# A change to a kernel

A Trainium2 kernel in raw Bass. Each change is traced through the code before it is run; then its result is given, and at the end why.

## The inputs

From the reference program:

~~~python
kernel_name = 'mk_lm_tower_d1_tok_ids512_r4_4382d6'
~~~

The reference program's inputs, by name, type and shape:

~~~text
x: int32 [2, 1024]
L0_tok_emb_weight: float32 [125, 128]
L0_tok_conv_weight: float32 [128, 1, 2]
L0_attn_w_qkv: float32 [1536, 128]
L0_attn_u_qkv: float32 [128]
L0_attn_sigma_qkv: float32 []
L0_attn_w_out: float32 [128, 512]
L0_attn_b_out: float32 [128]
L0_attn_u_out: float32 [512]
L0_attn_sigma_out: float32 []
L0_attn_temperature: float32 []
L0_ffn_controller: float32 [128, 16, 4]
L0_ffn_f1: float32 [128, 16, 4, 32]
L0_ffn_f2: float32 [16, 4, 32, 128]
~~~

## The kernel

This version passes the check below. Parts that the changes do not touch are left out, as marked.

~~~python
import numpy as np
from contextlib import ExitStack
import concourse.bass as bass
from concourse import mybir
F32 = mybir.dt.float32
F32R = mybir.dt.float32r
BF16 = mybir.dt.bfloat16
I32 = mybir.dt.int32
# ... lines 9 to 15 stand in the diff
H, DH = 8, 64
NT = SEQ // P
TILES = B * NT
# ... lines 19 to 22 left out
CW = 2 * P
HALF = SEQ // 2
GROUP = 16
ES = 64
F = 32
PAIRS = B * SEQ // (2 * GROUP)
GROUPS = 2 * PAIRS
PPT = PAIRS // TILES
NK = ES * F // P
QMAX = 127.0
ROUND = 12582912.0
NEG = -3.0e38
# ... lines 35 to 41 stand in the diff
            return ctx.enter_context(nc.sbuf_tensor(name, shape, dt))
        def sem(name):
# ... lines 44 to 49 stand in the diff
        ones = sb("ones", [P, P])
# ... lines 51 to 54 left out
        emb_sb = sb("emb_sb", [P, D])
        conv_sb = sb("conv_sb", [P, 2, D])
        quant = sb("quant", [P, 3 * D])
        table = sb("table", [P, 2, D])
        qs = sb("qs", [P, 8])
        wv_sb = sb("wv_sb", [P, H * DH])
        wo_sb = sb("wo_sb", [P, H // 2, D])
# ... lines 62 to 67 stand in the diff
        x2 = sb("x2", [P, TILES, D])
        x2t = sb("x2t", [P, B * SEQ])
        xt = sb("xt", [P, SEQ])
# ... lines 71 to 73 left out
        q_st = sb("q_st", [P, 2, SEQ], F32R)
        k_hi = sb("k_hi", [P, 2, SEQ], F32R)
        k_lo = sb("k_lo", [P, 2, SEQ], F32R)
        v_all = sb("v_all", [P, NT, H, P], F32R)
        v_slot = sb("v_slot", [P, 2, NT, P], F32R)
# ... lines 79 to 84 left out
        arena = sb("arena", [P, 8 * SEQ])
# ... lines 86 to 90 left out
        one_hot = [probs_flat[:, 2 * SEQ * b:2 * SEQ * b + SEQ + 1] for b in range(B)]
        x2_flat = x2[:, :, :].rearrange("p t d -> p (t d)")
        tok_sb = [x2_flat[:, SEQ * b:SEQ * (b + 1)].bitcast(I32) for b in range(B)]
# ... lines 94 to 104 stand in the diff
        o_pair = arena[:, 6 * SEQ:8 * SEQ].rearrange("p (s n) -> p s n", s=2)
        inter_p = arena[:, :].rearrange("p (j d) -> p j d", d=D)
        v_flat = v_all[:, :, :, :].rearrange("p t h c -> p (t h c)").bitcast(F32)
# ... lines 108 to 114 left out
        logits = arena[:, 0:SEQ]
        wait_passed = sem("wait_passed")
# ... lines 117 to 124 stand in the diff
        setup_pe = sem("setup_pe")
        setup_act = sem("setup_act")
        setup_pool = sem("setup_pool")
        one_hot_ready = sem("one_hot_ready")
        h_mm = sem("h_mm")
        h_ready = sem("h_ready")
# ... lines 131 to 137 left out
        xt_done = sem("xt_done")
# ... lines 139 to 144 stand in the diff
        work_mm = sem("work_mm")
        work_hi = sem("work_hi")
        work_read = sem("work_read")
# ... lines 148 to 183 left out
        N_CONST = 14
        def wait_apart(engine, semaphore, value):
            engine.wait_ge(semaphore, value)
            engine.sem_inc(wait_passed, 1)
# ... lines 188 to 194 stand in the diff
        LAST = {**SUM, (1, 3): "t0", (1, 5): "t1", (1, 7): "l0"}
        PAIR_WORK = [FIRST, MID, MID, SWITCH, AGAIN, MID, MID, LAST, {}]
# ... lines 197 to 207 stand in the diff
        def transposes_bank(t, a, drain):
            return 2 * (t - 1) + a if drain and t > 0 else TRANS + a
        def int_bank(c, q):
            return 4 * ((c + 1) % 2) + q
        def int_parts(c, q):
            experts = inter_t.rearrange("p j (u e) -> p e j u", u=2)
            return (experts[:, 16 * c + q:16 * c + 16:4, :, :],
# ... lines 215 to 221 stand in the diff
                self.index = p + i
                self.step0 = 2 * SPH * p + 2 * SPH * i
                self.chunk0 = 2 * CPH * p + 2 * CPH * i
                self.head_pair = p + i % 4
# ... lines 226 to 232 stand in the diff
                return self.use(*next(x for x in self.work if self.work[x] == kind))
            def high(self, k, t):
# ... lines 235 to 245 left out
        def _(pool):
# ... lines 247 to 267 left out
            pool.wait_ge(const_ready, count[0])
            const(pool.affine_select(out=quad[:, :], in_=quad[:, :], compare_op=ALU.is_ge, fill=0.0,
# ... lines 270 to 282 stand in the diff
                pool.tensor_tensor(rstd[:, tiles], rstd[:, tiles], powers[:, 0:tiles.stop - tiles.start], ALU.pow
# ... lines 284 to 286 left out
            pool.wait_ge(setup_dve, SETUP_RATIO)
            pool.tensor_tensor(norm_sb[:, 26:28], norm_sb[:, 24:26], powers[:, 2 * NT:2 * NT + 2],
                               ALU.pow).then_inc(setup_pool, 1)
            def add_bias(b):
# ... lines 291 to 298 stand in the diff
                pool.wait_ge(x2_done, 4 * j + 4)
                pool.tensor_copy(quarter(x2_hi, j), x2[:, 4 * j:4 * j + 4, :]).then_inc(x2_hi_done, 1)
# ... lines 301 to 317 left out
            def divide(pair):
                for k in range(2):
                    for t in range(SPH):
# ... lines 321 to 328 left out
                        if k == 1 and t < 2 and pair.i > 0:
# ... lines 330 to 332 left out
                            half = slice(t * HALF, (t + 1) * HALF)
                            pool.tensor_tensor(o_pair[:, 0, half], o_pair[:, 0, half], o_pair[:, 1, half],
                                               ALU.add).then_inc(o_summed, 1)
                        if (k, t) == (1, 4) and pair.i == 7:
                            pool.wait_ge(scores_ready, B * SPB - SPH)
# ... lines 338 to 343 stand in the diff
            pool.wait_ge(work_mm, Pair(7).use_of("l0"))
# ... lines 345 to 354 left out
        def _(sp):
            sp.dma_start(emb_sb[0:VOCAB, :], emb).then_inc(tables_loaded, 16)
# ... lines 357 to 363 stand in the diff
                             ).then_inc(w_loaded, 16)
            def head_part(k, which):
                rows = slice(DH * k, DH * (k + 1))
                for part in range(2):
                    half = slice(DH * part, DH * (part + 1))
                    for dst, w, low in ((q_st, 0, part), (k_hi, 1, 0), (k_lo, 1, 1)):
                        if w == which:
                            sp.dma_start(dst[half, k, :].bitcast(F32), pair_qk[rows, w, low, :]
                                         ).then_inc(qk_loaded[k], 16)
            def head_qk(k):
                head_part(k, 0)
                head_part(k, 1)
# ... lines 376 to 398 stand in the diff
                    sp.dma_start(o_pair[side, part, :], o_slot[DH * part:DH * (part + 1), k, :]
                                 ).then_inc(o_moved[k], 16)
# ... lines 401 to 415 stand in the diff
                    wait_apart(sp, work_mm, pair.use_of("k1"))
                    weights(pair.head_pair + 2)
                    wait_apart(sp, qk_split, 4 * pair.index + 4)
                    wait_apart(sp, scores_ready, pair.step0 + SPH)
# ... lines 420 to 433 left out
        def _(pe):
            def embed(c):
                b, bank = c // 2, c if c < 2 else WORK
                for t in range(4 * (c % 2), 4 * (c % 2) + 4):
                    dst = ps[:, bank, (t % 4) * P:(t % 4 + 1) * P]
                    pe.matmul(dst, one_hot[b][:, t * P:(t + 1) * P], table[:, 0, :], start=True, stop=False)
# ... lines 440 to 460 stand in the diff
                if t % 4 == 3:
# ... lines 462 to 492 stand in the diff
                own = t // 4
                for c in (1 - own, own):
                    bank = ps[:, SCORES + 2 * (t % 2) + c, :]
                    q = q_st[:, k, t * P:(t + 1) * P]
                    half = slice(c * HALF, (c + 1) * HALF)
# ... lines 498 to 502 left out
            def transposes(n, t, a, bank, begins):
# ... lines 504 to 508 left out
                for q in range(4):
                    col = (4 * a + q) * P
# ... lines 511 to 522 stand in the diff
                        ins = pe.matmul(ps[:, PV_BANK, 0:CW], v_slot[:, slot, jt, :], src[:, c_local % 2, jt, :],
                                        start=jt == 0 and src is pt_hi, stop=jt == NT - 1 and src is pt_lo)
                if quarter == 3:
                    ins.then_inc(pv_done, 1)
            def lagging(pair, k, t, drain=False):
                n = pair.step0 + k * SPH + t
                fresh = pair.i == 0 and k == 0
                tr = not (fresh and t < T_LAG) and not (drain and t >= T_LAG)
                late = t - PV_LAG - (t % 2 == 0)
                pv = not (fresh and late < 0) and not (drain and late >= 0)
# ... lines 533 to 550 stand in the diff
                    ins = pe.matmul(ps[u * ES:(u + 1) * ES, bank, :], ctrl_sb[:, :],
                                    x2_pairs[:, b * PAIRS // 2:(b + 1) * PAIRS // 2, u, :], start=True, stop=True)
                return ins
            def project_output(src, weights, c, bank):
                for j in range(4):
                    tile = 4 * c + j
                    ins = pe.matmul(ps[:, bank, j * P:(j + 1) * P], src[:, tile * P:(tile + 1) * P], weights,
                                    start=True, stop=True)
                return ins
            def work(pair, k, t):
# ... lines 561 to 578 stand in the diff
                    if kind[0] == "x":
                        pe.wait_ge(xhat_done, 2 * NT)
# ... lines 581 to 677 left out
            for i in range(TILES):
# ... lines 679 to 683 left out
                for j in range(PPT):
                    ins = pe.matmul(ps[32 * j:32 * (j + 1), i % 4, 0:D], perm[:, PPT * i + j, :],
                                    inter_p[:, PPT * i + j, :], start=True, stop=True, tile_position=(0, 32 * j))
# ... lines 687 to 718 stand in the diff
                if which == 0:
                    return act.activation(dst, ps[:, WORK, :], ACT.Copy, scale=q_scale)
                return act.activation(dst, ps[:, WORK, :], ACT.Copy)
# ... lines 722 to 744 stand in the diff
                    high_values(int(kind[1]), WORK).then_inc(work_hi, 1)
                elif kind[0] == "e":
                    tiles = slice(4 * int(kind[1]), 4 * int(kind[1]) + 4)
                    act.activation(h_sb[:, tiles, :], ps[:, WORK, :].rearrange("p (t d) -> p t d", d=D),
                                   ACT.Relu).then_inc(h_ready, 1)
# ... lines 750 to 781 left out
            def exponentials(pair, k, t):
                n = pair.step0 + k * SPH + t
                act.wait_ge(max_done, n + 1)
                if not (pair.i == 0 and k == 0 and t < 4):
                    act.wait_ge(pt_ready, 2 * n - 6)
                act.activation(probs[:, t % 4, :].rearrange("p (a c) -> p a c", a=2),
                               ps[:, SCORES + 2 * (t % 2):SCORES + 2 * (t % 2) + 2, :], ACT.Exp,
                               bias=neg_max[:, t % 4:t % 4 + 1],
                               accum_out=row_sum[:, t % 4:t % 4 + 1]).then_inc(exp_done, 1)
            def pair_steps(pair):
# ... lines 792 to 800 stand in the diff
                    act.wait_ge(taken_mm, i + 1)
                    act.activation(taken[:, :, 8 * i:8 * i + 8].rearrange("p e g -> p g e"),
                                   ps[:, TAKEN + i % 4, :].rearrange("p (g e) -> p g e", e=ES),
                                   ACT.Copy).then_inc(taken_done, 1)
# ... lines 805 to 811 stand in the diff
                               ).then_inc(x2t_done, 1)
# ... lines 813 to 828 left out
        def _(dve):
            count = [0]
            def link(ins):
                count[0] += 1
                ins.then_inc(setup_dve, 1)
                dve.wait_ge(setup_dve, count[0])
            link(dve.memset(qs[:, :], 0.0))
# ... lines 836 to 857 stand in the diff
                dve.memset(one_hot[b][:, 0:1], 0.0).then_inc(one_hot_ready, 1)
# ... lines 859 to 870 stand in the diff
                first, end = NORMS[g]
                for t in range(first, end):
                    dve.wait_ge(stat_done, TILES_BEFORE[g] + t - first + 1)
                    ins = dve.bn_aggr(mv[:, t, :], stats[:, t, :])
                ins.then_inc(setup_norm, 1)
                dve.wait_ge(setup_norm, g + 1)
                dve.tensor_scalar(rstd[:, first:end], mv[:, first:end, 1], EPS, None, ALU.add).then_inc(aggr_done, 1)
            def normalise_tile(t, dst, done):
                dve.tensor_scalar(dst, h_sb[:, t, :], mv[:, t, 0:1], rstd[:, t:t + 1],
                                  ALU.subtract, ALU.mult).then_inc(done, 1)
            for g in range(2):
                dve.wait_ge(h_ready, g + 1)
# ... lines 883 to 930 stand in the diff
            def break_ties(b, bank):
                return dve.tensor_tensor(of_batch(logit, b), ps[:, bank, :].rearrange("p (j t) -> p j t", t=GROUP),
                                         tie[:, :].unsqueeze(1).broadcast_to([P, PAIRS // 2, GROUP]), ALU.add)
            def largest(b):
                dve.tensor_reduce(of_batch(group_max, b), of_batch(logit, b), AXX, ALU.max).then_inc(choose, 1)
# ... lines 936 to 973 left out
            def work(pair, k, t):
# ... lines 975 to 977 left out
                if kind[0] == "s":
                    dve.wait_ge(work_mm, pair.use(k, t))
# ... lines 980 to 990 stand in the diff
                fresh = pair.i == 0 and k == 0
                if (fresh and t < T_LAG) or (drain and t >= T_LAG):
# ... lines 993 to 1005 left out
            def maxima(pair, k, t):
                n = pair.step0 + k * SPH + t
                dve.wait_ge(scores_ready, n + 1)
                dve.tensor_reduce(neg_max[:, t % 4:t % 4 + 1],
                                  ps[:, SCORES + 2 * (t % 2):SCORES + 2 * (t % 2) + 2, :].rearrange(
                                      "p a c -> p (a c)"), AXX, ALU.max, negate=True).then_inc(max_done, 1)
            def pair_steps(pair):
                for k in range(2):
                    for t in range(SPH):
                        maxima(pair, k, t)
# ... lines 1016 to 1021 stand in the diff
                        if pair.i == 0:
# ... lines 1023 to 1066 left out
                    dve.tensor_copy(*int_parts(c, q)).then_inc(int_right, 1)
# ... lines 1068 to 1076 stand in the diff
    import concourse.bacc as bacc
    from concourse.bass_utils import run_bass_kernel_spmd
    a = {k: np.asarray(v) for k, v in inputs.items()}
# ... lines 1080 to 1098 stand in the diff
        "b_out": a["L0_attn_b_out"].reshape(1, D),
        "controller": a["L0_ffn_controller"].reshape(D, ES),
# ... lines 1101 to 1113 left out
~~~

## The check

Each version is built for the chip and then run in the instruction-level simulator with its race detector on. The run must end, and the outputs must be finite and agree with the reference within bounds. A version can fail by a data race, a semaphore race, a deadlock, NaN or inf, wrong values, a read of memory that it has not written, or a refusal by the build. The simulator fills memory that was never written with NaN and refuses most reads of bytes that still belong to an earlier tile.

## Change 1, to the kernel above

~~~diff
--- before.py
+++ after.py
@@ -9,7 +9,6 @@
 ALU = mybir.AluOpType
 ACT = mybir.ActivationFunctionType
 AXX = mybir.AxisListType.X
-MAX_OVER_PARTITIONS = bass.bass_isa.ReduceOp.max
 P = 128
 B, SEQ, D = 2, 1024, 128
 VOCAB = 125
@@ -35,7 +34,7 @@
 EPS = 1e-5
 TIE = 1e-6 / (GROUP - 1)
 T_LAG, PV_LAG = 3, 5
-def layer_kernel(nc, tok, emb, conv, w_pairs, wv, wqkv_rows, u_qkv, wo_pairs, wo_twice, wo_rows, u_out,
+def layer_kernel(nc, tok, emb, conv, w_pairs, w_twice, wv, wqkv_rows, u_cols, wo_pairs, wo_twice, wo_rows,
                  sigma_qkv, sigma_out, temperature, b_out, controller, f1, f2, out):
     with ExitStack() as ctx:
         def sb(name, shape, dt=F32):
@@ -44,6 +43,7 @@
             return ctx.enter_context(nc.semaphore(name))
         ps = ctx.enter_context(nc.psum_tensor("ps", [P, 8, 512], F32))
         SCORES, TRANS, PV_BANK, WORK = 0, 4, 6, 7
+        top, v_ps, u2_ps, square_ps = ps[:, 2, 0:VOCAB], ps[:, 3, 0:13], ps[:, WORK, 0:5], ps[:, 3, 0:4]
         ident = sb("ident", [P, P])
         ident_b = sb("ident_b", [P, P], BF16)
         neg_diag = sb("neg_diag", [P, P], BF16)
@@ -62,6 +62,7 @@
         wo_last = sb("wo_last", [P, 2, D])
         sig = sb("sig", [P, 3])
         norm_sb = sb("norm_sb", [P, 32])
+        u_sb = sb("u_sb", [P, 1 + H // 2])
         w_slot = sb("w_slot", [P, 2, P])
         b_sb = sb("b_sb", [P, D])
         h_sb = sb("h_sb", [P, TILES, D])
@@ -94,11 +95,10 @@
         hidden = probs_flat[:, 0:2 * SEQ].rearrange("p (k g) -> p k g", g=GROUPS)
         result = probs_flat[:, 2 * SEQ:4 * SEQ].rearrange("p (t d) -> p t d", d=D)
         perm = x2t[:, :].rearrange("p (j t) -> p j t", t=2 * GROUP)
-        wu_sb = arena[:, 0:12 * P].rearrange("p (t d) -> p t d", d=D)
+        wt_sb = arena[:, 0:8 * P].rearrange("p (i w c) -> p i w c", w=2, c=P)
         wr_sb = arena[:, 12 * P:24 * P].rearrange("p (t d) -> p t d", d=D)
         wor_sb = arena[:, 24 * P:24 * P + H * DH]
-        wou_sb = arena[:, 28 * P:28 * P + H * DH]
-        uo_row, u_row = xt[:, 0:H * DH], xt[:, H * DH:H * DH + D]
+        twice_sb = arena[:, 28 * P:32 * P].rearrange("p (w k c) -> p w k c", w=2, k=2)
         x_hat = [arena[:, 4 * SEQ:5 * SEQ].rearrange("p (t d) -> p t d", d=D), x2[:, NT:TILES, :]]
         pair_qk = arena[:, 0:4 * SEQ].rearrange("p (w l n) -> p w l n", w=2, l=2)
         o_slot = arena[:, 4 * SEQ:6 * SEQ].rearrange("p (s n) -> p s n", s=2)
@@ -117,8 +117,11 @@
         const_ready = sem("const_ready")
         tok_loaded = [sem(f"tok_loaded{b}") for b in range(B)]
         tables_loaded = sem("tables_loaded")
-        wqkv_loaded = sem("wqkv_loaded")
-        wout_loaded = sem("wout_loaded")
+        wt_loaded = sem("wt_loaded")
+        proj_loaded = sem("proj_loaded")
+        twice_loaded = sem("twice_loaded")
+        rows_loaded = sem("rows_loaded")
+        sig_loaded = sem("sig_loaded")
         attn_loaded = sem("attn_loaded")
         ffn_loaded = sem("ffn_loaded")
         setup_dve = sem("setup_dve")
@@ -139,6 +142,9 @@
         v_mm = sem("v_mm")
         v_hi_done = sem("v_hi_done")
         v_lo_done = sem("v_lo_done")
+        first_mm = sem("first_mm")
+        first_hi = sem("first_hi")
+        first_lo = sem("first_lo")
         w_loaded = sem("w_loaded")
         qk_loaded = [sem(f"qk_loaded{i}") for i in range(2)]
         vs_loaded = [sem(f"vs_loaded{i}") for i in range(2)]
@@ -188,7 +194,8 @@
         SUM = {(1, 2): "s0", (1, 4): "s1"}
         QK = {(0, 3): "q0", (0, 5): "q1", (0, 7): "k0", (1, 1): "k1"}
         MID = {**QK, **SUM}
-        FIRST = {(0, 0): "e2", (0, 1): "e3", **QK}
+        FIRST = {(0, 0): "e2", (0, 1): "e3", (0, 4): "dk0", (0, 5): "dk1", (0, 6): "dq0", (0, 7): "dq1",
+                 (1, 1): "q0", (1, 2): "q1", (1, 3): "k0", (1, 4): "k1"}
         SWITCH = {(0, 0): "x0", (0, 1): "x1", (0, 2): "q0", (0, 3): "q1", (0, 5): "k0", (0, 7): "k1",
                   (1, 0): "v0", (1, 1): "v1", (1, 3): "v2", (1, 5): "v3", (1, 6): "v4", (1, 7): "v5", **SUM}
         AGAIN = {(0, 0): "v6", (0, 1): "v7", **MID}
@@ -197,11 +204,11 @@
         def order(work):
             return sorted(work)
         def highs(work):
-            return [x for x in order(work) if work[x][0] == "v"]
+            return [x for x in order(work) if work[x][0] in "dv"]
         def splits(work):
             return [x for x in order(work) if work[x][0] in "qk"]
-        USES = [4 + sum(len(w) for w in PAIR_WORK[:i]) for i in range(9)]
-        HIGHS = [4 + sum(len(highs(w)) for w in PAIR_WORK[:i]) for i in range(9)]
+        USES = [sum(len(w) for w in PAIR_WORK[:i]) for i in range(9)]
+        HIGHS = [sum(len(highs(w)) for w in PAIR_WORK[:i]) for i in range(9)]
         NORMS = [(0, 4), (4, 8), (8, 16), (0, 8), (8, 12), (12, 16)]
         TILES_BEFORE = [sum(b - a for a, b in NORMS[:g]) for g in range(len(NORMS))]
         LAST_OUTPUTS = [(0, 0, WORK), (0, 1, TRANS), (1, 0, TRANS + 1), (1, 1, WORK)]
@@ -215,7 +222,8 @@
                     ps[:, int_bank(c, q), :].rearrange("p (k j u) -> p k j u", k=4, u=2))
         CHOICES = (0, 1, PV_BANK, WORK)
         TAKEN = 2
-        SETUP_QK = {"k0": WORK, "k1": 0, "q0": 1, "q1": 2}
+        FIRST_HEAD = {"dk0": WORK, "dk1": TRANS, "dq0": 2, "dq1": TRANS + 1}
+        FIRST_VALUES = [PV_BANK, TRANS, TRANS + 1, PV_BANK, TRANS, TRANS + 1, PV_BANK, WORK]
         class Pair:
             def __init__(self, i, p=0):
                 self.work, self.b, self.i = PAIR_WORK[i], i // 4, i
@@ -226,7 +234,7 @@
                 self.head = 2 * p + 2 * (i % 4)
                 self.uses = len(MID) * p + USES[i]
                 self.highs = HIGHS[i]
-                self.slot_loads = 16 * p + 16 * (i + 1)
+                self.slot_loads = 16 * p + 16 * i
             def use(self, k, t):
                 return self.uses + order(self.work).index((k, t)) + 1
             def use_of(self, kind):
@@ -270,13 +278,6 @@
                                      base=31, pattern=[[32, 4]], channel_multiplier=-1))
             const(pool.tensor_scalar(tie[:, :], tie[:, :], TIE, 1.0, ALU.mult, ALU.mult))
             assert count[0] == N_CONST
-            pool.wait_ge(setup_dve, 3)
-            pool.partition_all_reduce(qs[:, 1:2], qs[:, 0:1], P, MAX_OVER_PARTITIONS).then_inc(setup_pool, 1)
-            pool.wait_ge(wqkv_loaded, 32)
-            pool.tensor_tensor(wu_sb, wr_sb, u_row.unsqueeze(1).broadcast_to([P, 12, D]), ALU.mult
-                               ).then_inc(setup_pool, 1)
-            pool.wait_ge(wout_loaded, 16 * 5)
-            pool.tensor_tensor(wou_sb, wor_sb, uo_row, ALU.mult).then_inc(setup_pool, 1)
             def deviations(g):
                 tiles = slice(*NORMS[g])
                 pool.wait_ge(aggr_done, g + 1)
@@ -291,8 +292,6 @@
                 pool.wait_ge(xhat_done, NT * (b + 1))
                 pool.tensor_tensor(h_sb[:, b * NT:(b + 1) * NT, :], h_sb[:, b * NT:(b + 1) * NT, :],
                                    b_sb[:, :].unsqueeze(1).broadcast_to([P, NT, D]), ALU.add).then_inc(bias_added, 1)
-            pool.wait_ge(attn_loaded, 64)
-            add_bias(0)
             def quarter(parts, j):
                 return parts[j // 2][:, 4 * (j % 2):4 * (j % 2) + 4, :]
             def token_high(j):
@@ -338,6 +337,9 @@
                             token_high(0)
                         if (k, t) == (1, 5) and pair.i == 7:
                             token_high(1)
+                        if (k, t) == (1, 5) and pair.i == 0:
+                            pool.wait_ge(attn_loaded, 32)
+                            add_bias(0)
                         if (k, t) == (1, 7) and pair.i == 0:
                             add_bias(1)
             run_pairs(pool, divide)
@@ -357,7 +359,7 @@
             sp.dma_start(conv_sb[0:VOCAB, :, :].rearrange("p k d -> p (k d)"),
                          conv.rearrange("(o k) d -> o (k d)", o=1).partition_broadcast(VOCAB)
                          ).then_inc(tables_loaded, 16)
-            for b in range(B):
+            def tokens(b):
                 sp.dma_start(tok_sb[b], tok[b:b + 1, :].partition_broadcast(P)).then_inc(tok_loaded[b], 16)
             def weights(index):
                 sp.dma_start(w_slot[:, :, :].rearrange("p w c -> p (w c)"), w_pairs[index, :, :]
@@ -376,23 +378,20 @@
             def head_v(h, k):
                 sp.dma_start(v_slot[:, k, :, :].bitcast(F32), v_all[:, :, h, :].bitcast(F32)
                              ).then_inc(vs_loaded[k], 16)
-            sp.dma_start(uo_row, u_out.partition_broadcast(P)).then_inc(wout_loaded, 16)
-            sp.dma_start(wor_sb, wo_rows).then_inc(wout_loaded, 16)
-            weights(0)
-            sp.dma_start(wv_sb[:, :], wv).then_inc(attn_loaded, 16)
+            tokens(0)
+            sp.dma_start(u_sb[:, :], u_cols).then_inc(wt_loaded, 16)
+            sp.dma_start(wt_sb.rearrange("p i w c -> p i (w c)"), w_pairs[0:H // 2].rearrange("i d c -> d i c")
+                         ).then_inc(wt_loaded, 16)
+            sp.dma_start(wv_sb[:, :], wv).then_inc(proj_loaded, 16)
+            sp.dma_start(wo_sb[:, :, :], wo_pairs).then_inc(proj_loaded, 16)
+            sp.dma_start(twice_sb.rearrange("p w k c -> p (w k c)"), w_twice).then_inc(twice_loaded, 16)
+            tokens(1)
+            weights(1)
             sp.dma_start(b_sb[:, :], b_out.partition_broadcast(P)).then_inc(attn_loaded, 16)
-            sp.dma_start(wo_sb[:, :, :], wo_pairs).then_inc(attn_loaded, 16)
             sp.dma_start(wo_last[:, :, :], wo_twice).then_inc(attn_loaded, 16)
             sp.dma_start(ctrl_sb[:, :], controller).then_inc(ffn_loaded, 16)
             sp.dma_start(f1_sb[:, :], f1).then_inc(ffn_loaded, 16)
             sp.dma_start(f2_sb[:, :, :], f2).then_inc(ffn_loaded, 16)
-            sp.wait_ge(work_read, 2)
-            head_part(0, 1)
-            sp.wait_ge(work_read, 4)
-            head_part(0, 0)
-            weights(1)
-            sp.wait_ge(v_lo_done, NT)
-            head_v(0, 0)
             def move_output(k):
                 side = slice(DH * k, DH * (k + 1))
                 for part in range(2):
@@ -401,15 +400,14 @@
             def pair_loads(pair):
                 if pair.i > 0:
                     wait_apart(sp, scores_ready, pair.step0)
-                head_qk(1)
+                    head_qk(1)
                 if pair.i == 4:
                     wait_apart(sp, work_read, pair.use_of("v7"))
                     wait_apart(sp, pv_done, pair.chunk0 - CPH)
                     head_v(0, 0)
                 if pair.i > 0:
                     wait_apart(sp, pv_done, pair.chunk0)
-                head_v(pair.head + 1, 1)
-                if pair.i > 0:
+                    head_v(pair.head + 1, 1)
                     wait_apart(sp, o_done, pair.chunk0)
                     move_output(1)
                 if pair.i < 7:
@@ -440,21 +438,31 @@
                     ins = pe.matmul(dst, one_hot[b][:, 1 + t * P:1 + (t + 1) * P], table[:, 1, :],
                                     start=False, stop=True)
                 return ins
+            pe.wait_ge(const_ready, N_CONST)
+            pe.wait_ge(setup_dve, SETUP_DIAG)
+            pe.matmul(top, ones[0:VOCAB, :], quant[0:VOCAB, 0:VOCAB], start=True, stop=True).then_inc(setup_pe, 1)
+            pe.wait_ge(wt_loaded, 32)
+            for t in range(12):
+                if t == 8:
+                    pe.wait_ge(proj_loaded, 32)
+                rows = wt_sb[:, t % 4, t // 4, :] if t < 8 else wv_sb[:, (t - 8) * P:(t - 7) * P]
+                pe.matmul(v_ps[:, t:t + 1], rows, u_sb[:, 0:1], start=True, stop=True)
+            for j in range(H // 2):
+                last = pe.matmul(v_ps[:, 12:13], wo_sb[:, j, :], u_sb[:, 1 + j:2 + j], start=j == 0,
+                                 stop=j == H // 2 - 1)
+            last.then_inc(setup_pe, 1)
             pe.wait_ge(setup_dve, SETUP_TABLES)
             pe.wait_ge(one_hot_ready, 2)
             embed(0).then_inc(h_mm, 1)
             embed(1).then_inc(h_mm, 1)
-            pe.wait_ge(setup_dve, SETUP_VECTORS)
+            pe.wait_ge(rows_loaded, 32)
+            pe.wait_ge(setup_act, 2)
             for t in range(12):
-                last = pe.matmul(ps[:, 6, 0:1], wr_sb[:, t, :], norm_sb[:, t:t + 1],
-                                 start=t == 0, stop=t == 11)
-            last.then_inc(setup_pe, 1)
+                pe.matmul(u2_ps[:, 0:1], wr_sb[:, t, :], norm_sb[:, t:t + 1], start=t == 0, stop=t == 11)
             for t in range(4):
-                last = pe.matmul(ps[:, 7, t:t + 1], wor_sb[:, t * P:(t + 1) * P], norm_sb[:, 12:13],
+                last = pe.matmul(u2_ps[:, 1 + t:2 + t], wor_sb[:, t * P:(t + 1) * P], norm_sb[:, 12:13],
                                  start=True, stop=True)
             last.then_inc(setup_pe, 1)
-            pe.wait_ge(setup_act, 3)
-            pe.wait_ge(const_ready, N_CONST)
             for t in range(NT):
                 pe.wait_ge(xhat_done, t + 1)
                 ins = pe.transpose(ps[:, 5 + t // 4, (t % 4) * P:(t % 4 + 1) * P], x_hat[0][:, t, :], ident[:, :])
@@ -462,31 +470,38 @@
                     ins.then_inc(xt_mm, 1)
             def project_values(t, bank):
                 return pe.matmul(ps[:, bank, :], xt[:, t * P:(t + 1) * P], wv_sb[:, :], start=True, stop=True)
-            def project_qk(kind, bank=WORK):
+            def project_qk(kind):
                 which, c = "qk".index(kind[0]), int(kind[1])
-                return pe.matmul(ps[:, bank, :], w_slot[:, which, :], xt[:, c * HALF:(c + 1) * HALF],
+                return pe.matmul(ps[:, WORK, :], w_slot[:, which, :], xt[:, c * HALF:(c + 1) * HALF],
                                  start=True, stop=True)
-            pe.wait_ge(h_ready, 2)
-            pe.wait_ge(w_loaded, 16)
-            for kind in SETUP_QK:
-                pe.wait_ge(xt_done, int(kind[1]) + 1)
-                project_qk(kind, SETUP_QK[kind]).then_inc(work_mm, 1)
-                if kind == "k0":
+            def project_twice(kind, k, bank):
+                which, c = "qk".index(kind[1]), int(kind[2])
+                return pe.matmul(ps[:, bank, :], twice_sb[:, which, k, :], xt[:, c * HALF:(c + 1) * HALF], start=True, stop=True)
+            pe.wait_ge(twice_loaded, 16)
+            for kind, bank in FIRST_HEAD.items():
+                pe.wait_ge(xt_done, int(kind[2]) + 1)
+                project_twice(kind, 0, bank).then_inc(first_mm, 1)
+                if kind == "dk0":
                     pe.wait_ge(setup_dve, SETUP_SQUARES)
-                    pe.matmul(ps[:, 4, 0:4], ones[:, :], norm_sb[:, 18:22], start=True, stop=True
+                    pe.matmul(square_ps, ones[:, :], norm_sb[:, 18:22], start=True, stop=True
                               ).then_inc(setup_pe, 1)
-            pe.wait_ge(attn_loaded, 64)
-            pe.wait_ge(setup_dve, SETUP_RATIO)
-            for t in range(NT):
-                if t == 3:
-                    pe.wait_ge(work_read, 1)
-                if t >= 4:
-                    pe.wait_ge(v_lo_done, t - 3)
-                project_values(t, 4 + t % 4).then_inc(v_mm, 1)
-            pe.wait_ge(work_read, 4)
+            def first_values(t):
+                for i in (2 * t, 2 * t + 1):
+                    if i == 2:
+                        pe.wait_ge(first_lo, 4)
+                    if i >= 3:
+                        pe.wait_ge(v_lo_done, 2 * min(i - 2, 4))
+                    if i == 7:
+                        pe.wait_ge(work_read, 2)
+                    project_values(i, FIRST_VALUES[i]).then_inc(v_mm, 1)
             def scores(pair, k, t):
                 n = pair.step0 + k * SPH + t
-                if t == 0:
+                if pair.i == 0:
+                    if k == 0 and t == 0:
+                        pe.wait_ge(first_lo, 3)
+                    if k == 1 and t in (0, 4):
+                        pe.wait_ge(work_read, pair.use_of("dq1" if t else "dq0"))
+                elif t == 0:
                     pe.wait_ge(qk_loaded[k], 6 * pair.slot_loads)
                 if not (pair.i == 0 and k == 0 and t < 2):
                     pe.wait_ge(exp_done, n - 1)
@@ -511,12 +526,14 @@
                     ins = pe.transpose(ps[:, bank, q * P:(q + 1) * P],
                                        probs[:, (t - T_LAG) % 4, col:col + P], ident[:, :])
                 ins.then_inc(pt_ready, 1)
-            def values(chunk, c_local, slot, slot_loads, quarter, begins):
+            def values(chunk, c_local, slot, slot_loads, quarter, begins, direct):
                 if quarter == 0:
                     pe.wait_ge(lo_done, 4 * chunk + 4)
                     if not begins:
                         pe.wait_ge(o_done, chunk)
-                    if c_local == 0:
+                    if begins:
+                        pe.wait_ge(v_lo_done, 2 * NT)
+                    if c_local == 0 and not direct:
                         pe.wait_ge(vs_loaded[slot], slot_loads)
                 for jt in (2 * quarter, 2 * quarter + 1):
                     for src in (pt_hi, pt_lo):
@@ -533,18 +550,19 @@
                 c_local = late // 2 % CPH
                 chunk = pair.chunk0 + k * CPH + late // 2
                 slot = k if late >= 0 else 1 - k
-                loads = pair.slot_loads - (16 if k == 0 and late < 0 else 0)
                 if fresh and t == T_LAG:
-                    pe.wait_ge(v_lo_done, NT)
+                    pe.wait_ge(v_lo_done, 12)
                 for half in range(2):
                     if tr:
                         transposes(n, t, half, transposes_bank(t, half, drain),
                                    (fresh and t == T_LAG) or (drain and t > 0))
+                if fresh and t < 4:
+                    first_values(t)
                 work(pair, k, t)
                 for half in range(2):
                     if pv:
-                        values(chunk, c_local, slot, loads, half + (2 if t % 2 == 0 else 0),
-                               fresh and t == PV_LAG)
+                        values(chunk, c_local, slot, pair.slot_loads, half + (2 if t % 2 == 0 else 0),
+                               fresh and t == PV_LAG, pair.i == 0 and (k, late) >= (0, 0))
             def expert_logits(b, bank):
                 x2_pairs = x2t[:, :].rearrange("p (j u t) -> p j u t", u=2, t=GROUP)
                 for u in range(2):
@@ -561,18 +579,20 @@
                 kind = pair.work.get((k, t))
                 if not kind:
                     return
-                pe.wait_ge(work_read, pair.use(k, t) - 1)
+                if kind != "e2":
+                    pe.wait_ge(work_read, pair.use(k, t) - 1)
                 if kind == "q0":
-                    pe.wait_ge(w_loaded, 16 * (pair.index + 2))
+                    pe.wait_ge(w_loaded, 16 * (pair.index + 1))
                 if kind in ("q0", "q1") and pair.i == 3:
                     pe.wait_ge(xt_done, 2 + int(kind[1]) + 1)
                 if kind[0] in "qk":
                     ins = project_qk(kind)
+                elif kind[0] == "d":
+                    ins = project_twice(kind, 1, WORK)
                 elif kind[0] == "v":
                     ins = project_values(int(kind[1]), WORK)
                 elif kind[0] == "e":
                     pe.wait_ge(one_hot_ready, 2 * B)
-                    pe.wait_ge(v_lo_done, NT)
                     ins = embed(int(kind[1]))
                 elif kind[0] in "xt":
                     c = int(kind[1])
@@ -687,32 +707,32 @@
                 ins.then_inc(res_mm, 1)
         @block.scalar
         def _(act):
-            act.dma_start(u_row, u_qkv.partition_broadcast(P)).then_inc(wqkv_loaded, 16)
-            act.dma_start(wr_sb, wqkv_rows).then_inc(wqkv_loaded, 16)
             for i, x in enumerate((sigma_qkv, sigma_out, temperature)):
-                act.dma_start(sig[:, i:i + 1], x.partition_broadcast(P)).then_inc(wout_loaded, 16)
+                act.dma_start(sig[:, i:i + 1], x.partition_broadcast(P)).then_inc(sig_loaded, 16)
+            act.wait_ge(tok_loaded[0], 16)
+            act.dma_start(wr_sb, wqkv_rows).then_inc(rows_loaded, 16)
+            act.dma_start(wor_sb, wo_rows).then_inc(rows_loaded, 16)
             def embedded(c):
                 act.wait_ge(h_mm, c + 1)
                 act.activation(h_sb[:, 4 * c:4 * c + 4, :], ps[:, c, :].rearrange("p (t d) -> p t d", d=D),
                                ACT.Relu).then_inc(h_ready, 1)
-            act.wait_ge(wout_loaded, 16 * 5)
+            act.wait_ge(sig_loaded, 48)
             act.activation(norm_sb[:, 28:29], sig[:, 2:3], ACT.Exp).then_inc(setup_act, 1)
+            act.wait_ge(setup_pe, 2)
+            act.activation(norm_sb[:, 0:13], v_ps, ACT.Copy).then_inc(setup_act, 1)
             embedded(0)
             embedded(1)
-            act.wait_ge(setup_pe, 1)
-            act.activation(norm_sb[:, 13:14], ps[:, 6, 0:1], ACT.Copy).then_inc(setup_act, 1)
-            act.wait_ge(setup_pe, 2)
-            act.activation(norm_sb[:, 14:18], ps[:, 7, 0:4], ACT.Copy).then_inc(setup_act, 1)
+            act.wait_ge(setup_pe, 3)
+            act.activation(norm_sb[:, 13:18], u2_ps, ACT.Copy).then_inc(setup_act, 1)
             for c in range(2):
                 act.wait_ge(xt_mm, c + 1)
                 act.activation(xt[:, c * HALF:(c + 1) * HALF], ps[:, 5 + c, :], ACT.Copy).then_inc(xt_done, 1)
             q_scale, v_scale = norm_sb[:, 31:32], norm_sb[:, 29:30]
-            def high_qk(kind, bank):
-                which, c = "qk".index(kind[0]), int(kind[1])
-                dst = pair_qk[:, which, 0, c * HALF:(c + 1) * HALF].bitcast(F32R)
-                if which == 0:
-                    return act.activation(dst, ps[:, bank, :], ACT.Copy, scale=q_scale)
-                return act.activation(dst, ps[:, bank, :], ACT.Copy)
+            def high_twice(kind, k, bank):
+                half = slice(int(kind[2]) * HALF, (int(kind[2]) + 1) * HALF)
+                if kind[1] == "q":
+                    return act.activation(q_st[:, k, half], ps[:, bank, :], ACT.Copy, scale=q_scale)
+                return act.activation(k_hi[:, k, half], ps[:, bank, :], ACT.Copy)
             def whole_qk(kind):
                 which, c = "qk".index(kind[0]), int(kind[1])
                 dst = pair_qk[:, which, 1, c * HALF:(c + 1) * HALF]
@@ -722,23 +742,30 @@
             def high_values(t, bank):
                 return act.activation(v_all[:, t, :, 0:DH], ps[:, bank, :].rearrange("p (h c) -> p h c", c=DH),
                                       ACT.Copy, scale=v_scale)
-            for j, kind in enumerate(SETUP_QK):
-                act.wait_ge(work_mm, j + 1)
-                if kind == "q0":
+            for j, (kind, bank) in enumerate(FIRST_HEAD.items()):
+                act.wait_ge(first_mm, j + 1)
+                if kind == "dq0":
                     act.wait_ge(setup_dve, SETUP_SCALES)
-                high_qk(kind, SETUP_QK[kind]).then_inc(work_hi, 1)
-            for t in range(NT):
-                act.wait_ge(v_mm, t + 1)
-                high_values(t, 4 + t % 4).then_inc(v_hi_done, 1)
+                high_twice(kind, 0, bank).then_inc(first_hi, 1)
+            def first_values(t):
+                for i in (2 * t, 2 * t + 1):
+                    act.wait_ge(v_mm, i + 1)
+                    bank = ps[:, FIRST_VALUES[i], :].rearrange("p (h c) -> p h c", c=DH)
+                    act.activation(v_slot[:, 0:2, i, 0:DH], bank[:, 0:2, :], ACT.Copy, scale=v_scale
+                                   ).then_inc(v_hi_done, 1)
+                    act.activation(v_all[:, i, 2:H, 0:DH], bank[:, 2:H, :], ACT.Copy, scale=v_scale
+                                   ).then_inc(v_hi_done, 1)
             def work(pair, k, t):
                 kind = pair.work.get((k, t))
                 if not kind or kind[0] in "sl":
                     return
                 act.wait_ge(work_mm, pair.use(k, t))
                 if kind[0] in "qk":
-                    if kind == "q0":
+                    if kind == "q0" and pair.i > 0:
                         act.wait_ge(qk_loaded[1], 6 * pair.slot_loads)
                     whole_qk(kind).then_inc(work_read, 1)
+                elif kind[0] == "d":
+                    high_twice(kind, 1, WORK).then_inc(work_hi, 1)
                 elif kind[0] == "v":
                     if kind == "v0":
                         act.wait_ge(vs_loaded[1], pair.slot_loads)
@@ -792,9 +819,14 @@
                 for k in range(2):
                     for t in range(SPH):
                         lagging(pair, k, t)
+                        first = pair.i == 0 and k == 0 and t < 4
+                        if first:
+                            first_values(t)
+                            exponentials(pair, k, t)
                         work(pair, k, t)
                         output(pair, k, t)
-                        exponentials(pair, k, t)
+                        if not first:
+                            exponentials(pair, k, t)
             run_pairs(act, pair_steps)
             def take(tiles):
                 for i in tiles:
@@ -805,7 +837,7 @@
             for t in range(PV_LAG):
                 lagging(Pair(8), 0, t, drain=True)
                 output(Pair(8), 0, t, drain=True)
-            act.wait_ge(vs_loaded[1], 16 * 8)
+            act.wait_ge(vs_loaded[1], 16 * 7)
             for c in range(2):
                 act.wait_ge(x2t_mm, c + 1)
                 act.activation(x2t[:, (2 + c) * HALF:(3 + c) * HALF], ps[:, TRANS + c, :], ACT.Copy
@@ -836,22 +868,21 @@
             link(dve.memset(table[:, :, :], 0.0))
             dve.wait_ge(tables_loaded, 32)
             link(dve.tensor_reduce(qs[0:VOCAB, 0:1], emb_sb[0:VOCAB, :], AXX, ALU.max, apply_absolute_value=True))
-            link(dve.tensor_reduce(qs[0:VOCAB, 2:3], conv_sb[0:VOCAB, :, :].rearrange("p k d -> p (k d)"), AXX,
-                                   ALU.max, apply_absolute_value=True))
-            dve.wait_ge(setup_pool, 1)
-            link(dve.tensor_scalar(qs[0:VOCAB, 3:5], qs[0:VOCAB, 1:3], 1.0 / QMAX, None, ALU.mult))
-            link(dve.reciprocal(qs[0:VOCAB, 5:7], qs[0:VOCAB, 3:5]))
-            parts = [(emb_sb[0:VOCAB, :], quant[0:VOCAB, 0:D], 0),
-                     (conv_sb[0:VOCAB, :, :].rearrange("p k d -> p (k d)"), quant[0:VOCAB, D:3 * D], 1)]
-            for w, q, i in parts:
+            dve.wait_ge(const_ready, N_CONST)
+            link(dve.tensor_scalar(quant[0:VOCAB, 0:VOCAB], ident[0:VOCAB, 0:VOCAB], qs[0:VOCAB, 0:1], None, ALU.mult))
+            assert count[0] == SETUP_DIAG
+            def scale(i):
+                link(dve.tensor_scalar(qs[0:VOCAB, 3 + i:4 + i], qs[0:VOCAB, 1 + i:2 + i], 1.0 / QMAX, None, ALU.mult))
+                link(dve.reciprocal(qs[0:VOCAB, 5 + i:6 + i], qs[0:VOCAB, 3 + i:4 + i]))
+            def quantise(w, q, i):
                 link(dve.tensor_scalar(q, w, qs[0:VOCAB, 5 + i:6 + i], ROUND, ALU.mult, ALU.add))
                 link(dve.tensor_scalar(q, q, ROUND, qs[0:VOCAB, 3 + i:4 + i], ALU.subtract, ALU.mult))
                 link(dve.tensor_tensor(q, q, w, ALU.subtract))
                 link(dve.tensor_tensor(q, w, q, ALU.add))
-            for k in range(2):
-                link(dve.tensor_tensor(table[0:VOCAB, k, :], quant[0:VOCAB, 0:D],
-                                       quant[0:VOCAB, D * (k + 1):D * (k + 2)], ALU.mult))
-            assert count[0] == SETUP_TABLES
+            conv_flat = conv_sb[0:VOCAB, :, :].rearrange("p k d -> p (k d)")
+            link(dve.tensor_reduce(qs[0:VOCAB, 2:3], conv_flat, AXX, ALU.max, apply_absolute_value=True))
+            scale(1)
+            quantise(conv_flat, quant[0:VOCAB, D:3 * D], 1)
             def rows_of(b):
                 dve.wait_ge(tok_loaded[b], 16)
                 dve.wait_ge(const_ready, N_CONST)
@@ -859,12 +890,14 @@
                 dve.tensor_scalar(one_hot[b][:, 1:SEQ + 1], tok_sb[b], float(VOCAB - 1), vocab_id[:, :],
                                   ALU.min, ALU.is_equal).then_inc(one_hot_ready, 1)
             rows_of(0)
-            dve.wait_ge(setup_pool, 2)
-            link(dve.tensor_reduce(norm_sb[:, 0:12], wu_sb, AXX, ALU.add))
-            dve.wait_ge(setup_pool, 3)
-            link(dve.tensor_reduce(norm_sb[:, 12:13], wou_sb, AXX, ALU.add))
-            assert count[0] == SETUP_VECTORS
-            rows_of(1)
+            dve.wait_ge(setup_pe, 1)
+            link(dve.tensor_reduce(qs[0:VOCAB, 1:2], top[0:VOCAB, :], AXX, ALU.max))
+            scale(0)
+            quantise(emb_sb[0:VOCAB, :], quant[0:VOCAB, 0:D], 0)
+            for k in range(2):
+                link(dve.tensor_tensor(table[0:VOCAB, k, :], quant[0:VOCAB, 0:D],
+                                       quant[0:VOCAB, D * (k + 1):D * (k + 2)], ALU.mult))
+            assert count[0] == SETUP_TABLES
             def tile_statistics(t):
                 dve.bn_stats(stats[:, t, :], h_sb[:, t, :]).then_inc(stat_done, 1)
             def variances(g):
@@ -883,48 +916,60 @@
                 for t in range(*NORMS[g]):
                     tile_statistics(t)
                 variances(g)
+            sq = norm_sb[:, 22:24]
+            scratch = quant[:, 0:12]
+            def squares(a, n, col):
+                v = norm_sb[:, a:a + n]
+                link(dve.tensor_tensor(scratch[:, 0:n], v, v, ALU.mult))
+                link(dve.tensor_reduce(norm_sb[:, col:col + 1], scratch[:, 0:n], AXX, ALU.add))
+            dve.wait_ge(setup_act, 2)
+            squares(0, 12, 18)
+            squares(12, 1, 19)
             for g in range(2):
                 dve.wait_ge(rstd_done, g + 1)
                 for t in range(*NORMS[g]):
                     normalise_tile(t, x_hat[0][:, t, :], xhat_done)
             dve.wait_ge(setup_act, 3)
-            sq = norm_sb[:, 22:24]
-            scratch = quant[:, 0:12]
-            for a, n, col in ((0, 12, 18), (12, 1, 19), (13, 1, 20), (14, 4, 21)):
-                v = norm_sb[:, a:a + n]
-                link(dve.tensor_tensor(scratch[:, 0:n], v, v, ALU.mult))
-                link(dve.tensor_reduce(norm_sb[:, col:col + 1], scratch[:, 0:n], AXX, ALU.add))
+            squares(13, 1, 20)
+            squares(14, 4, 21)
             assert count[0] == SETUP_SQUARES
-            dve.wait_ge(setup_pe, 3)
-            link(dve.reciprocal(sq, ps[:, 4, 2:4]))
-            link(dve.tensor_tensor(norm_sb[:, 24:26], ps[:, 4, 0:2], sq, ALU.mult))
+            dve.wait_ge(setup_pe, 4)
+            link(dve.reciprocal(sq, square_ps[:, 2:4]))
+            link(dve.tensor_tensor(norm_sb[:, 24:26], square_ps[:, 0:2], sq, ALU.mult))
             assert count[0] == SETUP_RATIO
-            dve.wait_ge(setup_pool, 4)
-            dve.wait_ge(wout_loaded, 16 * 5)
-            dve.wait_ge(setup_act, 3)
+            dve.wait_ge(setup_pool, 1)
+            dve.wait_ge(sig_loaded, 48)
             link(dve.tensor_tensor(norm_sb[:, 29:31], norm_sb[:, 26:28], sig[:, 0:2], ALU.mult))
             link(dve.scalar_tensor_tensor(norm_sb[:, 31:32], norm_sb[:, 29:30], norm_sb[:, 28:29],
                                           norm_sb[:, 29:30], ALU.mult, ALU.mult))
             assert count[0] == SETUP_SCALES
             q_scale, v_scale, o_scale = norm_sb[:, 31:32], norm_sb[:, 29:30], norm_sb[:, 30:31]
             dve.wait_ge(const_ready, N_CONST)
-            def low_qk(kind, bank):
-                which, c = "qk".index(kind[0]), int(kind[1])
-                high = pair_qk[:, which, 0, c * HALF:(c + 1) * HALF]
-                dst = pair_qk[:, which, 1, c * HALF:(c + 1) * HALF].bitcast(F32R)
-                if which == 0:
-                    return dve.scalar_tensor_tensor(dst, ps[:, bank, :], q_scale, high, ALU.mult, ALU.subtract)
-                return dve.tensor_tensor(dst, ps[:, bank, :], high, ALU.subtract)
+            def low_twice(kind, k, bank):
+                half = slice(int(kind[2]) * HALF, (int(kind[2]) + 1) * HALF)
+                if kind[1] == "q":
+                    low = q_st[DH:P, k, half]
+                    return dve.scalar_tensor_tensor(low, ps[DH:P, bank, :], q_scale[DH:P, :], low.bitcast(F32),
+                                                    ALU.mult, ALU.subtract)
+                return dve.tensor_tensor(k_lo[:, k, half], ps[:, bank, :], k_hi[:, k, half].bitcast(F32), ALU.subtract)
             def low_values(t, bank):
                 return dve.scalar_tensor_tensor(
                     v_all[:, t, :, DH:P], ps[:, bank, :].rearrange("p (h c) -> p h c", c=DH), v_scale,
                     v_all[:, t, :, 0:DH].bitcast(F32), ALU.mult, ALU.subtract)
-            for j, kind in enumerate(SETUP_QK):
-                dve.wait_ge(work_hi, j + 1)
-                low_qk(kind, SETUP_QK[kind]).then_inc(work_read, 1)
-            for t in range(NT):
-                dve.wait_ge(v_hi_done, t + 1)
-                low_values(t, 4 + t % 4).then_inc(v_lo_done, 1)
+            for j, (kind, bank) in enumerate(FIRST_HEAD.items()):
+                dve.wait_ge(first_hi, j + 1)
+                low_twice(kind, 0, bank).then_inc(first_lo, 1)
+            rows_of(1)
+            def first_values(t):
+                for i in (2 * t, 2 * t + 1):
+                    bank = ps[:, FIRST_VALUES[i], :].rearrange("p (h c) -> p h c", c=DH)
+                    dve.wait_ge(v_hi_done, 2 * i + 2)
+                    dve.scalar_tensor_tensor(v_slot[:, 0:2, i, DH:P], bank[:, 0:2, :], v_scale,
+                                             v_slot[:, 0:2, i, 0:DH].bitcast(F32), ALU.mult, ALU.subtract
+                                             ).then_inc(v_lo_done, 1)
+                    dve.scalar_tensor_tensor(v_all[:, i, 2:H, DH:P], bank[:, 2:H, :], v_scale,
+                                             v_all[:, i, 2:H, 0:DH].bitcast(F32), ALU.mult, ALU.subtract
+                                             ).then_inc(v_lo_done, 1)
             def of_batch(a, b):
                 return a[:, b * PAIRS // 2:(b + 1) * PAIRS // 2]
             logit = logits.rearrange("p (j t) -> p j t", t=GROUP)
@@ -980,11 +1025,14 @@
                     add_output((pair.i - 1) // 4 * NT + 4 * int(kind[1]), WORK)
                     return
                 if kind == "l0":
-                    dve.wait_ge(qk_loaded[1], 6 * 16 * 8)
+                    dve.wait_ge(qk_loaded[1], 6 * 16 * 7)
                     dve.wait_ge(work_mm, pair.use(k, t))
                     break_ties(0, WORK).then_inc(work_read, 1)
                     return
                 dve.wait_ge(work_hi, pair.high(k, t))
+                if kind[0] == "d":
+                    low_twice(kind, 1, WORK).then_inc(work_read, 1)
+                    return
                 low_values(int(kind[1]), WORK).then_inc(work_read, 1)
             def lagging(pair, k, t, drain=False):
                 n = pair.step0 + k * SPH + t
@@ -1016,6 +1064,8 @@
                         if not (pair.i == 0 and k == 0 and t == 0):
                             reciprocals(pair, k, t)
                         lagging(pair, k, t)
+                        if pair.i == 0 and k == 0 and t < 4:
+                            first_values(t)
                         work(pair, k, t)
                         if (k, t) == (1, 7) and pair.i in (0, 4):
                             dve.wait_ge(bias_added, 1 + pair.i // 4)
@@ -1068,9 +1118,9 @@
             for i in range(TILES):
                 dve.wait_ge(res_mm, i + 1)
                 dve.tensor_tensor(result[:, i, :], ps[:, i % 4, 0:D], h_sb[:, i, :], ALU.add).then_inc(result_done, 1)
-SETUP_TABLES = 16
-SETUP_VECTORS = SETUP_TABLES + 2
-SETUP_SQUARES = SETUP_VECTORS + 8
+SETUP_DIAG = 4
+SETUP_TABLES = 20
+SETUP_SQUARES = SETUP_TABLES + 8
 SETUP_RATIO = SETUP_SQUARES + 2
 SETUP_SCALES = SETUP_RATIO + 2
 def kernel(**inputs):
@@ -1080,19 +1130,20 @@
     w = a["L0_attn_w_qkv"]
     wo = a["L0_attn_w_out"]
     pairs = w[:2 * H * DH].reshape(2, H // 2, P, D).transpose(1, 3, 0, 2).reshape(H // 2, D, 2 * P)
+    first = w[:2 * H * DH].reshape(2, H, DH, D)[:, :2]
     wo_t = wo.reshape(D, H, DH).transpose(2, 1, 0)
     arrays = {
         "tok": a["x"].astype(np.int32, copy=False),
         "emb": a["L0_tok_emb_weight"],
         "conv": a["L0_tok_conv_weight"].reshape(D, 2).T,
         "w_pairs": np.concatenate([pairs, pairs[:2]], axis=0),
+        "w_twice": np.stack([first, first], axis=2).transpose(4, 0, 1, 2, 3).reshape(D, 4 * P),
         "wv": w[2 * H * DH:].T,
         "wqkv_rows": w.reshape(12, P, D).transpose(1, 0, 2),
-        "u_qkv": a["L0_attn_u_qkv"].reshape(1, D),
+        "u_cols": np.concatenate([a["L0_attn_u_qkv"].reshape(1, D), a["L0_attn_u_out"].reshape(H // 2, P)]).T,
         "wo_pairs": wo_t.reshape(DH, H // 2, 2, D).transpose(2, 0, 1, 3).reshape(P, H // 2, D),
         "wo_twice": np.concatenate([wo_t[:, H - 2:], wo_t[:, H - 2:]], axis=0),
         "wo_rows": wo,
-        "u_out": a["L0_attn_u_out"].reshape(1, H * DH),
         "sigma_qkv": a["L0_attn_sigma_qkv"].reshape(1, 1),
         "sigma_out": a["L0_attn_sigma_out"].reshape(1, 1),
         "temperature": a["L0_attn_temperature"].reshape(1, 1),
~~~

### Trace

1. The diff, hunk by hunk.
- Constants and signature: the Pool reduce op goes; `w_twice` and `u_cols` replace `u_qkv` and `u_out`.
- PSUM views: `top` in bank 2, `v_ps` and `square_ps` in bank 3, `u2_ps` in bank 7.
- SBUF: `u_sb` [P,5]; `wt_sb` at arena 0..1023, `twice_sb` at 3584..4095.
- Semaphores: `wt_loaded`, `proj_loaded`, `twice_loaded`, `rows_loaded`, `sig_loaded`, `first_mm`, `first_hi`, `first_lo`.
- Tables: `FIRST` gains dk0, dk1, dq0, dq1; `USES` and `HIGHS` start at 0; `slot_loads` drops by 16; `FIRST_HEAD` and `FIRST_VALUES` name banks.
- Pool: the all-reduce and two products go; `add_bias(0)` moves to pair 0 (1,5).
- SP: new loads; pair 0 loads no slots for itself.
- PE: matmuls for `top`, `v_ps`, `u2_ps`; head 0 is projected directly; `first_values(t)` runs in steps 0 to 3.
- ACT and DVE: matching splits into `q_st`, `k_hi`, `k_lo`, `v_slot`, `v_all`; setup counts change.
- Host: `w_twice` and `u_cols` are built.

2. Do the setup counts hold? DVE links: two memsets, emb reduce, diagonal = 4 = `SETUP_DIAG`; conv reduce 5, `scale(1)` 7, `quantise` 11, reduce of `top` 12, `scale(0)` 14, `quantise` 18, two tables 20. Four `squares` give 28, then 30 and 32. `setup_pe`: top 1, v 2, u2 3, squares 4, as waited. `setup_pool` now has the single `ALU.pow` increment, and DVE waits 1. These agree.

3. Is the diagonal replaced too early? `quant[0:VOCAB, 0:VOCAB]` is read by PE for `top`. The conv quantise writes columns 128 and up; the emb quantise follows `dve.wait_ge(setup_pe, 1)`. Closed. The ones-matmul places every partition's maximum along the free axis, so the reduction yields the global maximum.

4. Is the power iteration the same? `wt_sb[:, t % 4, t // 4, :]` holds rows 128t to 128t+127 of the weight with d on partitions. For t=0 that is q pair 0, for t=7 k pair 3; t=8..11 use `wv_sb`. The dot product with `u_sb[:, 0:1]` is the old `norm_sb[:, t]`. `wo_sb[:, j, :]` has row 64w+c for head 2j+w, matching u_out index 128j+p. Both loads are waited (32 and 32). Correct.

5. Does `w_twice` give the split layout? `[:, :2]`, stacked and transposed to (D, w, k, 2, 64), gives 512 columns; each `twice_sb[:, which, k, :]` is one head doubled. ACT writes high values in all rows; DVE overwrites rows 64..127 of `q_st` with the low part and writes `k_lo`. The old DMAs put q high and low in the two halves, and doubled k high and k low. Same contents. The in-place operands all start at partition 64, one quadrant.

6. Setup banks. `dk0` in bank 7 follows the ACT read of `u2_ps`, since `xt_done` comes later on the FIFO ACT queue. `dk1` and `dq1` (banks 4, 5) wait `xt_done` 2, after both transpose banks are read. Bank 3 is rewritten by `square_ps` after `setup_act` 2. First scores wait `first_lo` 3: k complete, q half 0 complete, bank 2 read. Bank 3's DVE read precedes those increments. Scores at t=4 need q half 1, covered by `if i == 2: pe.wait_ge(first_lo, 4)`. Closed.

7. Load counts. For k=1, `head_qk(1)` runs for pairs 1..7, so pair i waits 96i and the tail waits 6*16*7. The `values` wait occurs only with `c_local == 0`. For negative `late`, -6, -4, -2 give c_local 1, 2, 3, so dropping the old minus 16 is harmless. Pair 0 is `direct`; its first chunk waits `v_lo_done` 16.

8. One-hot overlap: `one_hot[1]` lies in probs from 2048, slots 2 and 3. The e2 and e3 matmuls read it at t=0, 1. ACT handles e3 in `work` at t=1, before `exponentials` at t=2 writes slot 2. Closed.

9. Value banks, `FIRST_VALUES = [6, 4, 5, 6, 4, 5, 6, 7]`, two `v_lo_done` per tile. i=3 waits 2 (tile 0, bank 6); i=4 waits 4; i=5 waits 6; i=6 waits 8 (tile 3). Transposes at t=3 wait 12, so tiles 0..5 are read before banks 4 and 5 are reused. Bank 6's next use waits 16. Tile 7 goes to bank 7 after `pe.wait_ge(work_read, 2)`, so e2 and e3 were read first.

10. Who protects bank 7 after tile 7? PE writes it in `first_values(3)` at (0,3). The next writer is `project_twice(kind, 1, WORK)` for "dk0" at (0,4). `order` gives e2 use 1, e3 use 2, dk0 use 3, so `pe.wait_ge(work_read, pair.use(k, t) - 1)` waits for 2. That value was already met before tile 7. Tile 7's readers increment `v_hi_done` and `v_lo_done`, never `work_read`.

11. Does another wait at t=4 order it? Scores n=4 wait `exp_done` 3, the exponential of step 2. On ACT that precedes `first_values(3)`. Even scores n=5, if issued early, wait 4: the step-3 exponential follows ACT's tile-7 reads but needs only `max_done` 4. DVE's `maxima` of step 3 stands before DVE's `first_values(3)`, so the DVE reads remain unordered.

12. Transposes at t=4 reuse banks 4 and 5. Their waits are left out. The reads they would need are those of the t=3 transposes, done in `lagging(pair, k, 3)` on ACT and DVE, which precede `first_values(t)` in both programs. No `values` call happens at t=4: late = 4-5-1 = -2 and `fresh` makes `pv` false. The only wait for `v_lo_done` 16 is at t=5, after dk0 is issued.

13. Could scores run two steps ahead and supply the order? Scores n=6 before `lagging` of step 4 would need `exp_done` 5. ACT's step 4 runs `lagging` first, which needs the transposes of PE's step 4. That ordering would stall, so it cannot be the structure.

14. Effect: PE may write dk0 into bank 7 while DVE still reads tile 7 for `v_slot` and `v_all`. The Trainium skill's PSUM page says that a TensorE write and a VectorE read in one bank and quadrant are not arbitrated and raise a collision, so a semaphore must guard the bank. PE has only the stale count.

15. Remaining places: `add_bias(0)` waits `attn_loaded` 32, and two DMAs now increment it. `weights(1)` is the first slot load, matching 16*(index+1). Pair 0's `whole_qk` writes over `twice_sb` only at k1, after every d use was read. No fault there.

16. Forecast: counts, contents and other banks close. The unguarded reuse of bank 7 between value tile 7 and dk0 is the fault met first, an unordered PE write against DVE reads, and a race detector should report it. The residual doubt is the left-out transpose waits.

Verdict before the run: it fails with a data race (chance of passing: 13 in 100).

### Result

The version failed with a data race.

~~~text
PsumBankConflict: PSUM bank conflict (core 0): Activation READ(ps) and the earlier PE WRITE(ps) both use PSUM bank 7, partitions 0-31, and nothing orders them: the earlier instruction is PE instruction #128 and engine Activation is only synchronized with PE instructions through #114.
Prior Instruction I-1194 :  PE Matmult wait:S[work_read]>=2 out=[dt.float32@ps_set+3584:[[4096, 128], [1, 512]]] in=[dt.float32@xt_set:[[1024, 128], [1, 512]], dt.float32@arena_set+3968:[[8192, 128], [1, 128]]] start_tensor_calc=True stop_tensor_calc=True tile_size=(128, 128) tile_position=(0, 0)  update:S[work_mm]++1
Current Instruction I-4702 : ACT Activation wait:S[v_mm]>=8 out=[dt.float32r@v_slot_set+896:[[2048, 128], [1024, 2], [1, 64]]] in=[dt.float32@ps_set+3584:[[4096, 128], [1, 128]], 0, dt.float32@norm_sb_set+29:[[32, 128], [1, 1]], 0] func=ActivationFunctionType.Copy  update:S[v_hi_done]++1
~~~

## Trying a fix

Step 10 found this. PE #128 (I-1194) is "dk0" writing bank 7 behind the stale `work_read` 2; I-4702, waiting `v_mm` 8, is ACT's first read of value tile 7. The repair makes "dk0" wait `v_lo_done` 16, behind both engines' reads.

~~~diff
--- before.py
+++ after.py
@@ -589,4 +589,6 @@
                     ins = project_qk(kind)
                 elif kind[0] == "d":
+                    if kind == "dk0":
+                        pe.wait_ge(v_lo_done, 2 * NT)
                     ins = project_twice(kind, 1, WORK)
                 elif kind[0] == "v":
~~~

DVE makes increments 15 and 16 of `v_lo_done` only after `v_hi_done` 16, so the new wait covers ACT's and DVE's tile 7 reads. Those reads need nothing from PE after tile 7 is projected, so no deadlock is expected. No count moves. The risk is a second fault hidden later, in the rebuilt pair 0 or in left-out waits. Chance of passing: 77 in 100.

The patched version passed the check.

The run confirms that the added wait closes the reported conflict and exposes no second fault in the check; the patched version was not run on a chip. The patch cures the fault. It gives up only the freedom of PE to issue "dk0", and what follows it, before DVE has finished tile 7; the `values` call at step 5 already waited for the same count. The printed code shows no other place to mend.

## Why change 1 failed

In the earlier kernel tile 7 also went to bank 7 (`4 + t % 4`), and the next user, `embed`, stood behind `pe.wait_ge(v_lo_done, NT)`, which the change removes.

The deciding rule is in the Trainium skill's PSUM page: accesses by two engines to one bank and quadrant must be ordered. On a chip a collision raises an error and readers mostly get wrong data, and "dk0" can also overwrite tile 7 before it is read (not run).

The trace in hindsight. The forecast was right, and step 10 decided it. Steps 11, 14 and 16 dwell on DVE; the pair in the message is PE against ACT, whose tile 7 copy is unordered as well. Step 11 kept ACT ordered only on the condition of early scores, and the message settles that this ordering is absent. Steps 12 and 13 rested on left-out transpose waits and on the unseen placement of `scores`; the doubt that step 16 left about those waits is settled too. The patched version passed, which bears out the steps that closed the other banks and the counts as far as the check reaches.

To carry over. When a change alters the order in which a PSUM bank is used, check that the next access by another engine is ordered after the earlier ones, by a wait on a semaphore that those accesses signal or on one that is ordered after them. A use counter that those accesses do not raise, and whose counted increments are not ordered after them, gives no such order. Look also at which waits the change removed.
